# A change to a kernel

A Trainium2 kernel in raw Bass. Each change is traced through the code before it is run; then its result is given, and at the end why.

## The inputs

From the reference program:

~~~python
kernel_name = 'mk_metaformer_d1_conv_nchw128_r2_545e35'
_drawn_inputs = setup_inputs
def setup_inputs(seed: int=0):
    np.random.seed(seed)
    _w = jnp.asarray
    def _rec_inputs():
        import jax
        import jax.numpy as jnp
        _gk = jax.random.key(seed)
        x = -0.000125 + 0.9999 * jax.random.normal(jax.random.fold_in(_gk, 1), (4, 64, 128, 128), jnp.float32)
        return x
    x = _rec_inputs()
    def _L0_conv_setup():
        import jax, jax.numpy as jnp
        import numpy as np
        def _conv1x1(x, W, b):
            return jnp.einsum('oc,bchw->bohw', W, x) + b[None, :, None, None]
        key = jax.random.key(seed)
        ks = jax.random.split(key, 9)
        B, Cin, H, W = (4, 64, 128, 128)
        Ck, Cv = (64, 64)
        s = 0.02
        return {'x': jax.random.normal(ks[0], (B, Cin, H, W), dtype=jnp.float32), 'Wk': jax.random.normal(ks[1], (Ck, Cin), dtype=jnp.float32) * s, 'bk': jax.random.normal(ks[2], (Ck,), dtype=jnp.float32) * s, 'Wq': jax.random.normal(ks[3], (Ck, Cin), dtype=jnp.float32) * s, 'bq': jax.random.normal(ks[4], (Ck,), dtype=jnp.float32) * s, 'Wv': jax.random.normal(ks[5], (Cv, Cin), dtype=jnp.float32) * s, 'bv': jax.random.normal(ks[6], (Cv,), dtype=jnp.float32) * s, 'Wr': jax.random.normal(ks[7], (Cin, Cv), dtype=jnp.float32) * s, 'br': jax.random.normal(ks[8], (Cin,), dtype=jnp.float32) * s, 'head_count': 8}
    _L0_conv_all = _L0_conv_setup()
    _L0_conv_in = {k: v for k, v in _L0_conv_all.items() if k in ('Wk', 'bk', 'Wq', 'bq', 'Wv', 'bv', 'Wr', 'br')}
    del _L0_conv_all
    def _L0_ffn_setup():
        import jax, jax.numpy as jnp
        import numpy as np
        B, N, D, C, E, K = (8, 4096, 64, 64, 8, 2)
        key = jax.random.key(seed)
        k0, k1, k2 = jax.random.split(key, 3)
        x = jax.random.normal(k0, (B, N, D), dtype=jnp.float32)
        router_w = jax.random.normal(k1, (D, E), dtype=jnp.float32) * 0.05
        router_b = jnp.zeros((E,), dtype=jnp.float32)
        expert_w = jax.random.normal(k2, (E, D, C), dtype=jnp.float32) * (1.0 / np.sqrt(D))
        expert_b = jnp.zeros((E, C), dtype=jnp.float32)
        return {'x': x, 'router_w': router_w, 'router_b': router_b, 'expert_w': expert_w, 'expert_b': expert_b}
    _L0_ffn_all = _L0_ffn_setup()
    _L0_ffn_in = {k: v for k, v in _L0_ffn_all.items() if k in ('router_w', 'router_b', 'expert_w', 'expert_b')}
    del _L0_ffn_all
    return {'x': x, 'L0_conv_Wk': _L0_conv_in['Wk'], 'L0_conv_bk': _L0_conv_in['bk'], 'L0_conv_Wq': _L0_conv_in['Wq'], 'L0_conv_bq': _L0_conv_in['bq'], 'L0_conv_Wv': _L0_conv_in['Wv'], 'L0_conv_bv': _L0_conv_in['bv'], 'L0_conv_Wr': _L0_conv_in['Wr'], 'L0_conv_br': _L0_conv_in['br'], 'L0_ffn_router_w': _L0_ffn_in['router_w'], 'L0_ffn_router_b': _L0_ffn_in['router_b'], 'L0_ffn_expert_w': _L0_ffn_in['expert_w'], 'L0_ffn_expert_b': _L0_ffn_in['expert_b']}
def setup_inputs(seed=0):
    import zlib
    import numpy as np
    out = dict(_drawn_inputs(seed))
    spreads = {'L0_ffn_router_b': (0.0, 0.1), 'L0_ffn_expert_b': (0.0, 0.295)}
    factors = {'L0_conv_br': 3.255}
    for name, (base, spread) in spreads.items():
        noise = np.random.default_rng([zlib.crc32(name.encode()), seed]).standard_normal(out[name].shape)
        drawn = base * np.exp(spread * noise) if base else spread * noise
        out[name] = jnp.asarray(drawn.astype(out[name].dtype))
    for name, factor in factors.items():
        out[name] = (out[name] * factor).astype(out[name].dtype)
    return out
~~~

## The kernel

This version passes the check below. Parts that the changes do not touch are left out, as marked.

~~~python
from contextlib import ExitStack
import numpy as np
import concourse.bass as bass
from concourse import mybir
ALU = mybir.AluOpType
ACT = mybir.ActivationFunctionType
AX_X = mybir.AxisListType.X
F32 = mybir.dt.float32
F16 = mybir.dt.float16
BF16 = mybir.dt.bfloat16
P = 128
BATCH, C, HW = 4, 64, 128 * 128
HEADS = 8
E = 8
S = 2
NT = 512
NJ = NT // P
TPB = HW // (S * NT)
TILES = BATCH * TPB
GR = NJ * S
SE = S * E
CHUNKS = E // 2 * S
KIND = 8
LO = 2.0 ** -11
EPS_CONV, EPS_FFN = 1e-6, 1e-5
BIG = 1e30
# ... lines 27 to 32 stand in the diff
    half = np.arange(P) // C
    same = (half[:, None] == half[None, :]).astype(np.float32)
    centre = eye - same / C
# ... lines 36 to 55 left out
def metaformer_block(nc, x, Wk, bk, Wq, bq, Wv, bv, Wr, br, router_w, router_b, expert_w, expert_b,
# ... lines 57 to 59 left out
    with ExitStack() as ctx:
        def sb(name, shape, dt=F32):
            return ctx.enter_context(nc.sbuf_tensor(name, shape, dt))
        def sem(name):
            return ctx.enter_context(nc.semaphore(name))
        k32 = sb("k32", [P, 3 * P + C + 3 + E + S])
        eye = k32[:, 0:P]
# ... lines 67 to 78 left out
        wq_bd = sb("wq_bd", [P, P])
# ... lines 80 to 98 left out
        xin = sb("xin", [P, 2, NT])
        xT = sb("xT", [P, 2, NT])
        sq = sb("sq", [P, 2, NT])
        stat = sb("stat", [P, 7, GR])
        xnT = sb("xnT", [P, 2, NJ, P + 1])
        xn = sb("xn", [P, 2, NT])
        keys = sb("keys", [P, 2, NT])
        kept = sb("kept", [P, TPB * NT])
# ... lines 107 to 111 left out
        x1 = sb("x1", [P, 2, NT])
        lg = sb("lg", [P, TPB * NJ, NLG])
        ssq = sb("ssq", [P, TPB, GR])
        bstat = sb("bstat", [P, 5, TPB * GR])
# ... lines 116 to 127 left out
        bank = [ctx.enter_context(nc.psum_tensor(f"bank{i}", [P, NT], F32)) for i in range(8)]
        bA, bB, bC, bD, bE, bF, bG, bH = bank
# ... lines 130 to 137 left out
        x_in = [sem(f"x_in{i}") for i in range(2)]
        xT_ready = sem("xT_ready")
        xT_copied = sem("xT_copied")
# ... lines 141 to 146 stand in the diff
        xn_copied = sem("xn_copied")
        k_ready = sem("k_ready")
        k_done = sem("k_done")
        q_ready = sem("q_ready")
        q_done = sem("q_done")
        sum_done = sem("sum_done")
        fin_pe = sem("fin_pe")
        fin_dve = sem("fin_dve")
        attn_ready = sem("attn_ready")
        x1_done = sem("x1_done")
        x1_kept = sem("x1_kept")
        x1T_ready = sem("x1T_ready")
        x1_squared = sem("x1_squared")
        lg_ready = sem("lg_ready")
        lg_copied = sem("lg_copied")
        ssq_done = sem("ssq_done")
        dev_done = sem("dev_done")
        gate_dve = sem("gate_dve")
        exp_done = sem("exp_done")
        high_done = sem("high_done")
        low_done = sem("low_done")
        x1d_in = [sem(f"x1d_in{i}") for i in range(2)]
        gT_ready = sem("gT_ready")
        grows_done = sem("grows_done")
        gb_ready = [sem(f"gb_ready{s}") for s in range(S)]
        gb_copied = sem("gb_copied")
        z_dve = sem("z_dve")
        z_pool = sem("z_pool")
        prod_done = sem("prod_done")
        out_done = sem("out_done")
        stored = [sem(f"stored{i}") for i in range(2)]
# ... lines 178 to 186 stand in the diff
        def done(eng, signal, n, more=0):
            eng.wait_ge(signal, n + (more + credit.get(signal.name, 0)))
        def give_credit(eng, *signals):
            for s in signals:
                eng.sem_inc(s, credit[s.name])
# ... lines 192 to 195 left out
        def _(sp):
            count = [0]
            def load(dst, src):
                sp.dma_start(dst, src).then_inc(weights_in, 16)
                count[0] += 1
            def load_x(b, i, u):
                for s in range(S):
                    sp.dma_start(xin[C * s:C * s + C, u, :], x_t[b, s, :, i, :]).then_inc(x_in[u], 16)
            def spread(i, u):
                for s in range(S):
                    for d in range(2):
                        sp.dma_start(x1d[C * d:C * d + C, u, s, :],
                                     kept[C * s:C * s + C, bass.ds(i * NT, NT)]).then_inc(x1d_in[u], 16)
            def store(b, i, u):
                for s in range(S):
                    sp.dma_start(o_t[b, s, :, i, :], osb[C * s:C * s + C, u, :]).then_inc(stored[u], 16)
            give_credit(sp, *stored)
            sp.dma_start(k32[:, :], const32).then_inc(const_in, 16)
# ... lines 214 to 233 left out
            def batch(b, has_next):
                with sp.Fori(0, TPB // 2 - 1) as pair:
                    i = 2 * pair
                    for u in range(2):
                        done(sp, xT_ready, b * TPB + i + u + 1)
                        load_x(b, i + u + 2, u)
                for u in range(2):
                    done(sp, xT_ready, b * TPB + TPB - 1 + u)
                    load_x(b, u, u)
                with sp.Fori(0, TPB // 2 - 1) as pair:
                    i = 2 * pair
# ... lines 245 to 253 stand in the diff
                with sp.Fori(0, TPB // 2 - 1) as pair:
                    i = 2 * pair
                    for u in range(2):
                        t = b * TPB + i + u
                        for s in range(S):
                            done(sp, z_done[s], t * PAIRS + PAIRS)
                        spread(i + u + 2, u)
                        done(sp, out_done, t + 1)
                        store(b, i + u, u)
                for u in range(2):
                    done(sp, out_done, b * TPB + TPB - 1 + u)
                    store(b, TPB - 2 + u, u)
# ... lines 266 to 269 left out
            batch(BATCH - 1, False)
            for u in range(2):
                done(sp, stored[u], 16 * S * TILES // 2)
        def over_experts(a):
# ... lines 274 to 279 stand in the diff
            return g2[:, :, kind, :].unsqueeze(2).to_broadcast([P, 2 * NJ, copies, SE])
        @block.gpsimd
        def _(pool):
# ... lines 283 to 285 left out
            def products(b, i, u):
                t = b * TPB + i + u
                pool.wait_ge(x1d_in[u], b * (32 * TPB) + i * 32 + 64)
                for j in range(PAIRS):
# ... lines 290 to 292 left out
                    pool.tensor_tensor(z[:, c, :], gbs[:, j, :], x1d[:, u, 1, :], ALU.mult).then_inc(z_pool, 1)
            with pool.Fori(0, BATCH) as b:
                with pool.Fori(0, TPB // 2) as pair:
                    for u in range(2):
# ... lines 297 to 354 stand in the diff
                def high(n):
                    act.wait_ge(gate_dve, n * N_GATE + 19)
                    done(act, gT_ready, n)
                    for kind, k0, copies in ((0, 0, 1), (1, 2, 3)):
                        nc.scalar.copy(gT_kinds(k0, copies), gate_copies(kind, copies)).then_inc(high_done, 1)
                def low(n):
                    act.wait_ge(gate_dve, n * N_GATE + 20)
                    for kind, k0, copies in ((0, 1, 1), (1, 5, 3)):
                        nc.scalar.activation(gT_kinds(k0, copies), gate_copies(kind, copies), ACT.Copy,
                                             scale=1.0 / LO).then_inc(low_done, 1)
                def gate_rows(n, t, u):
                    done(act, gT_ready, n + 1)
                    done(act, gb_ready[0], t * PAIRS, -PAIRS)
                    nc.scalar.copy(grows[:, u, :], bB[:, u * (NT // 2):(u + 1) * (NT // 2)].bitcast(F16)
                                   ).then_inc(grows_done, 1)
                def copy_gates(t, *js):
                    for j in js:
# ... lines 372 to 384 stand in the diff
                    copy_gates(t + 1, 0)
                    if has_next:
                        high(n + 1)
                    copy_gates(t + 1, 1)
                    if has_next:
                        low(n + 1)
                    copy_gates(t + 1, 2, 3)
                    if has_next:
                        gate_rows(n + 1, t + 2, 0)
                    if has_second_next:
                        exponent(n + 2)
# ... lines 396 to 405 stand in the diff
            def then(ins, wait=True):
                n_set[0] += 1
                ins.then_inc(set_dve, 1)
# ... lines 409 to 446 left out
            then(dve.tensor_copy(wq_bd[:, :], bB[:, 0:P]), False)
            then(dve.tensor_copy(wvT[:, :], bC[:, 0:C]), False)
            then(dve.tensor_copy(wrT[0:C, :], bD[0:C, 0:C]), False)
            then(dve.tensor_copy(ew[:, :, :].rearrange("p a c -> p (a c)"), bE[:, 0:E // 2 * C]), False)
# ... lines 451 to 486 stand in the diff
                dve.wait_ge(fin_pe, pe_f + 1)
                dve.tensor_tensor(sT_sb[:, :], bF[:, 0:P], same_half, ALU.mult).then_inc(fin_dve, 1)
                dve.wait_ge(fin_pe, pe_f + 2)
                dve.wait_ge(fin_dve, dve_f + 2)
                dve.scalar_tensor_tensor(ctx_sb[:, 1, :], bv_row[:, :], s_sb[:, P:P + 1], bG[:, 0:C],
                                         ALU.mult, ALU.add).then_inc(fin_dve, 1)
                dve.wait_ge(fin_dve, dve_f + 3)
                dve.tensor_tensor(ctx_sb[:, 0, :], ctx_sb[:, 1, :], same_head, ALU.mult).then_inc(fin_dve, 1)
# ... lines 495 to 497 left out
                dve.tensor_tensor(ctxT_sb[:, 1, :], bF[0:C, C:P], ctxT_sb[:, 0, :], ALU.add).then_inc(fin_dve, 1)
# ... lines 499 to 503 left out
                def residual(h, u):
                    t = t0 + h * 2 + u
                    dve.wait_ge(attn_ready, t + 1)
                    dve.wait_ge(x_in[u], b * (32 * TPB) + h * 32 + (16 * TPB + 32))
                    done(dve, lg_ready, t, -1)
                    done(dve, x1_kept, t, -1)
                    dve.scalar_tensor_tensor(x1[:, u, :], attn_bank[u][:, :], br_col[:, 0:1], xin[:, u, :],
                                             ALU.add, ALU.add).then_inc(x1_done, 1)
                def measure(t, i, u):
                    done(dve, x1_squared, t + 1)
                    dve.tensor_reduce(ssq[:, i + u, :], sq[:, u, :].rearrange("p (g c) -> p g c", c=C),
                                      AX_X, ALU.add).then_inc(ssq_done, 1)
# ... lines 516 to 559 stand in the diff
                            if k[0]:
                                dve.wait_ge(gate_dve, own + k[0])
                            k[0] += 1
                            fn().then_inc(gate_dve, 1)
                        return run
                    def choose():
                        dve.wait_ge(exp_done, n + 1)
                        return dve.tensor_tensor(gl[:, :, :], gex[:, :, :], gk[:, 0], ALU.mult)
                    def left():
                        dve.wait_ge(high_done, n * 2 + 2)
                        return dve.tensor_tensor(g2[:, :, :, :], g2[:, :, :, :],
# ... lines 571 to 578 stand in the diff
                    def tied(j):
                        return lambda: dve.scalar_tensor_tensor(gk[:, j], gd[:, j], 0.0, first, ALU.is_ge, ALU.mult)
# ... lines 581 to 585 left out
                    steps = [
# ... lines 587 to 606 left out
                def product(h, u, j, *between):
                    t = t0 + h * 2 + u
                    if j == 0:
                        dve.wait_ge(x1d_in[u], b * (32 * TPB) + h * 64 + 64)
                    c = j * S
                    done(dve, gb_ready[0], t * PAIRS + j + 1)
                    done(dve, prod_done, t * CHUNKS, c + 1 - CHUNKS)
                    dve.tensor_tensor(z[:, c, :], gb_bank[0][j % 2][:, :], x1d[:, u, 0, :],
                                      ALU.mult).then_inc(z_dve, 1)
                    for step in between:
                        step()
                def result(h, u, *between):
                    t = t0 + h * 2 + u
                    done(dve, prod_done, t * CHUNKS + CHUNKS)
                    done(dve, stored[u], b * (16 * TPB) + h * 32)
                    dve.tensor_tensor(osb[:, u, :], out_bank[u][:, :], kept[:, bass.ds(h * (2 * NT) + u * NT, NT)],
                                      ALU.add).then_inc(out_done, 1)
                    for step in between:
                        step()
                def pair_of_tiles(h, now, ahead, has_next):
                    g, f = now or [lambda: None] * N_GATE, ahead or [lambda: None] * N_GATE
                    product(h, 0, 1, *g[10:13])
                    product(h, 0, 2, *g[13:16])
                    product(h, 0, 3, *g[16:19])
                    product(h, 1, 0, *g[19:20])
                    result(h, 0)
                    product(h, 1, 1, *f[0:2])
                    product(h, 1, 2, *f[2:4])
                    product(h, 1, 3, *f[4:6])
# ... lines 636 to 651 stand in the diff
                for j in range(NJ):
                    ins = pe.transpose(dst[:, j * P:(j + 1) * P], src[:, j * step:j * step + P], identity)
                return ins
# ... lines 655 to 659 left out
            pe.transpose(bB[:, 0:P], w_cen[:, 1, :], eye)
            pe.transpose(bC[:, 0:C], w_cen[0:C, 2, :], eye[0:C, 0:C])
            pe.transpose(bD[0:C, 0:C], w_nat[0:C, 3, 0:C], eye[0:C, 0:C])
# ... lines 663 to 680 stand in the diff
                    pe.matmul(bC[:, :], ones16[:, :], bk_rows[:, :, :].rearrange("p g c -> p (g c)"),
                              start=True, stop=False, skip_group_check=True)
                    for j in range(NJ):
                        ins = pe.matmul(bC[:, j * P:(j + 1) * P], xn[:, u, j * P:(j + 1) * P], wk_bd[:, :],
# ... lines 685 to 691 stand in the diff
                        ins = pe.matmul(bE[:, 0:P + 1], keys[:, u, j * P:(j + 1) * P], xnT[:, u, j, :],
# ... lines 693 to 708 stand in the diff
                keys_queries(t, 0)
                turn_back(t + 1, 1)
# ... lines 711 to 715 left out
                pe.transpose(bF[:, 0:P], s_sb[:, 0:P], eye).then_inc(fin_pe, 1)
# ... lines 717 to 719 left out
                pe.transpose(bF[:, 0:P], ctx_sb[:, :, :].rearrange("p a c -> p (a c)"), eye).then_inc(fin_pe, 1)
# ... lines 721 to 724 left out
                def attend(t, i, u):
                    done(pe, x1_done, t, -1)
                    pe.matmul(attn_bank[u][:, :], att[:, :], kept[:, bass.ds(i * NT, NT)],
                              start=True, stop=True).then_inc(attn_ready, 1)
                def route(t, u):
                    done(pe, x1_done, t + 1)
                    done(pe, x1_squared, t)
                    turned(bA, x1[:, u, :], eye).then_inc(x1T_ready, 1)
                    done(pe, lg_copied, t)
                    for j in range(NJ):
                        ins = pe.matmul(bC[:, j * P:(j + 1) * P], x1[:, u, j * P:(j + 1) * P], rw_bd[:, :],
                                        start=True, stop=True)
                    ins.then_inc(lg_ready, 1)
# ... lines 738 to 743 left out
                        route(t0 + i + u, u)
                attend(t0 + TPB - 1, TPB - 1, 1)
# ... lines 746 to 752 stand in the diff
                    ins.then_inc(gT_ready, 1)
                def broadcast(t, u, j, s):
                    if s == 1 and j == 0:
                        done(pe, grows_done, t + 1)
# ... lines 757 to 763 stand in the diff
                              skip_group_check=True)
# ... lines 765 to 770 stand in the diff
                            elif has_next:
                                broadcast(t + 1, 1 - u, j + AHEAD - PAIRS, s)
                        for s in range(S):
                            done(pe, z_done[s], t * PAIRS + j + 1)
                            pe.matmul(out_bank[u][C * s:C * s + C, :], ew[:, j, :], z[:, j * S + s, :], start=False,
                                      stop=(j == PAIRS - 1), skip_group_check=True).then_inc(prod_done, 1)
# ... lines 777 to 781 left out
                    for s in (1, 0):
                        broadcast(t0, 0, j, s)
# ... lines 784 to 791 stand in the diff
def kernel(**inputs):
    import numpy as _np
# ... lines 794 to 810 left out
~~~

## The check

Each version is built for the chip and then run in the instruction-level simulator with its race detector on. The run must end, and the outputs must be finite and agree with the reference within bounds. A version can fail by a data race, a semaphore race, a deadlock, NaN or inf, wrong values, a read of memory that it has not written, or a refusal by the build. The simulator fills memory that was never written with NaN and refuses most reads of bytes that still belong to an earlier tile. The race detector takes semaphore waits and drains, with what follows from them, as order. Queue order serves between TensorE's matmuls and transposes, except in the row-tile case below; on another engine it does not order a compute instruction's write after an earlier compute instruction's read, whatever the distance. It also counts as data races, when nothing orders them, two engines on one PSUM bank and 32-partition quadrant, reads included; two matmuls from different row tiles of one tiling mode into one bank and quadrant; and two Pool instructions in which different Q7 cores both read or both write the same 16 partitions, the cores being counted from each operand's start partition. A wait on an engine's compute instruction covers its earlier compute instructions. Most reads of SBUF or PSUM bytes last written under another tensor's name are refused, padding included.

## Change 1, to the kernel above

~~~diff
--- before.py
+++ after.py
@@ -27,6 +27,7 @@
 PG = 2 * GR
 PAIRS = E // 2
 AHEAD = 2
+EARLY = 6
 NLG = SE + S
 def constants():
     eye = np.eye(P, dtype=np.float32)
@@ -141,6 +142,8 @@
         xT_squared = sem("xT_squared")
         stat_own = sem("stat_own")
         norm_own = sem("norm_own")
+        norm_log = sem("norm_log")
+        dev_log = sem("dev_log")
         dev_root = sem("dev_root")
         norm_done = sem("norm_done")
         xn_ready = sem("xn_ready")
@@ -178,9 +181,9 @@
         credit = {norm_done: 2, sum_done: 2, q_ready: 2, lg_ready: 2, x1_kept: 2, x1_done: 2, ssq_done: 2,
                   out_done: 2, grows_done: 2, xT_squared: 1, xn_copied: 1, k_done: 1, q_done: 1, x1_squared: 1,
                   lg_copied: 1, gT_ready: 1, stored[0]: 16, stored[1]: 16,
-                  z_dve: PAIRS, gb_copied: PAIRS, z_pool: PAIRS, prod_done: CHUNKS, gb_ready[0]: 2 * PAIRS}
+                  z_dve: PAIRS, gb_copied: PAIRS, z_pool: PAIRS, prod_done: CHUNKS, gb_ready[0]: 2 * PAIRS, low_done: 2}
         credit = {s.name: n for s, n in credit.items()}
-        N_FIN_PE, N_FIN_DVE, N_STAT, N_DEV = 4, 9, 6, 7
+        N_FIN_PE, N_FIN_DVE, N_STAT, N_DEV = 4, 9, 8, 6
         N_GATE = 20
         N_SET_CEN, N_SET_DVE = 14, 36
         N_LOADS = S * (7 + KIND - 2) + 4
@@ -245,9 +248,10 @@
                     for u in range(2):
                         done(sp, x1_done, b * TPB + i + u + 1)
                         load_x(b, i + u + 2, u)
-                done(sp, x1_kept, b * TPB + TPB)
+                done(sp, x1_kept, b * TPB + 2)
                 for u in range(2):
                     spread(u, u)
+                done(sp, x1_kept, b * TPB + TPB)
                 if has_next:
                     for u in range(2):
                         load_x(b + 1, u, u)
@@ -274,6 +278,7 @@
             return a.unsqueeze(2).to_broadcast([P, PG, E])
         def by_half(a):
             return a.rearrange("p (a s) e -> p a s e", s=S)
+        part_groups = [slice(0, EARLY * GR), slice(EARLY * GR, TPB * GR)]
         def gT_kinds(k0, copies):
             return gT[:, :, k0 * SE:(k0 + copies) * SE].rearrange("p a (k r) -> p a k r", k=copies)
         def gate_copies(kind, copies):
@@ -297,58 +302,59 @@
                         products(b, 2 * pair, u)
         @block.scalar
         def _(act):
-            give_credit(act, x1_kept, grows_done, gb_copied, xT_squared, xn_copied, k_done, q_done, x1_squared)
+            give_credit(act, x1_kept, grows_done, gb_copied, xT_squared, xn_copied, k_done, q_done, x1_squared, low_done)
             act.wait_ge(weights_in, 16 * N_LOADS)
-            with act.Fori(0, BATCH) as b:
-                def take_x(t, u):
-                    act.wait_ge(xT_ready, t + 1)
-                    done(act, norm_done, t, -1)
-                    nc.scalar.copy(xT[:, u, :], bA[:, :]).then_inc(xT_copied, 1)
-                    nc.scalar.activation(sq[:, u, :], bA[:, :], ACT.Square, scale=C ** -0.5).then_inc(xT_squared, 1)
-                def root(t):
-                    act.wait_ge(stat_own, t * N_STAT + N_STAT)
-                    done(act, norm_done, t)
-                    nc.scalar.activation(stat[:, 6, :], stat[:, 5, :], ACT.Sqrt).then_inc(norm_own, 1)
-                def take_xn(t, u):
-                    act.wait_ge(xn_ready, t + 1)
-                    done(act, q_ready, t, -1)
-                    nc.scalar.copy(xn[:, u, :], bB[:, :]).then_inc(xn_copied, 1)
-                def take_kq(t, u, i):
+            def take_x(t, u):
+                act.wait_ge(xT_ready, t + 1)
+                done(act, norm_done, t, -1)
+                nc.scalar.copy(xT[:, u, :], bD[:, :]).then_inc(xT_copied, 1)
+                nc.scalar.activation(sq[:, u, :], bD[:, :], ACT.Square, scale=C ** -0.5).then_inc(xT_squared, 1)
+            def root(t):
+                act.wait_ge(stat_own, t * N_STAT + 5)
+                done(act, norm_done, t)
+                nc.scalar.activation(stat[:, 5, :], stat[:, 4, :], ACT.Ln).then_inc(norm_log, 1)
+                act.wait_ge(norm_log, t + 1)
+                nc.scalar.activation(stat[:, 6, :], stat[:, 5, :], ACT.Exp, scale=-0.5).then_inc(norm_own, 1)
+            def take_xn(t, u):
+                act.wait_ge(xn_ready, t + 1)
+                done(act, q_ready, t, -1)
+                nc.scalar.copy(xn[:, u, :], bB[:, :]).then_inc(xn_copied, 1)
+            def batch(b, has_next):
+                t0 = b * TPB
+                n0 = b * (TPB // 2)
+                def take_kq(i, u):
+                    t = t0 + i + u
                     act.wait_ge(k_ready, t + 1)
                     done(act, sum_done, t, -1)
                     nc.scalar.activation(keys[:, u, :], bC[:, :], ACT.Relu).then_inc(k_done, 1)
                     done(act, q_ready, t + 1)
-                    nc.scalar.activation(kept[:, bass.ds(i * NT, NT)], bD[:, :], ACT.Relu,
+                    nc.scalar.activation(kept[:, bass.ds((i + u) * NT, NT)], bA[:, :], ACT.Relu,
                                          bias=bq_col[:, 0:1]).then_inc(q_done, 1)
-                t0 = b * TPB
-                take_x(t0, 0)
-                root(t0)
-                take_x(t0 + 1, 1)
-                take_xn(t0, 0)
                 with act.Fori(0, TPB // 2 - 1) as pair:
                     i = 2 * pair
                     for u in range(2):
-                        root(t0 + i + u + 1)
-                        take_kq(t0 + i + u, u, i + u)
                         take_x(t0 + i + u + 2, u)
+                        take_kq(i, u)
+                        root(t0 + i + u + 2)
                         take_xn(t0 + i + u + 1, 1 - u)
-                root(t0 + TPB - 1)
-                take_kq(t0 + TPB - 2, 0, TPB - 2)
+                take_kq(TPB - 2, 0)
                 take_xn(t0 + TPB - 1, 1)
-                take_kq(t0 + TPB - 1, 1, TPB - 1)
-                with act.Fori(0, TPB // 2) as pair:
-                    i = 2 * pair
-                    for u in range(2):
-                        t = t0 + i + u
-                        done(act, x1_done, t + 1)
-                        done(act, attn_ready, t + 1)
-                        nc.scalar.copy(kept[:, bass.ds((i + u) * NT, NT)], x1[:, u, :]).then_inc(x1_kept, 1)
-                        act.wait_ge(x1T_ready, t + 1)
-                        done(act, ssq_done, t, -1)
-                        nc.scalar.activation(sq[:, u, :], bA[:, :], ACT.Square, scale=C ** -0.5).then_inc(x1_squared, 1)
-                act.wait_ge(dev_done, b * N_DEV + 4)
-                nc.scalar.activation(bstat[:, 4, :], bstat[:, 3, :], ACT.Sqrt).then_inc(dev_root, 1)
-                n0 = b * (TPB // 2)
+                take_kq(TPB - 2, 1)
+                def keep(i, u):
+                    t = t0 + i + u
+                    done(act, x1_done, t + 1)
+                    done(act, attn_ready, t + 1)
+                    nc.scalar.copy(kept[:, bass.ds((i + u) * NT, NT)], x1[:, u, :]).then_inc(x1_kept, 1)
+                    act.wait_ge(x1T_ready, t + 1)
+                    done(act, ssq_done, t, -1)
+                    nc.scalar.activation(sq[:, u, :], bA[:, :], ACT.Square, scale=C ** -0.5).then_inc(x1_squared, 1)
+                def dev_roots(part):
+                    g = part_groups[part]
+                    n = 2 * b + part
+                    act.wait_ge(dev_done, n * N_DEV + 3)
+                    nc.scalar.activation(bstat[:, 3, g], bstat[:, 2, g], ACT.Ln).then_inc(dev_log, 1)
+                    act.wait_ge(dev_log, n + 1)
+                    nc.scalar.activation(bstat[:, 4, g], bstat[:, 3, g], ACT.Exp, scale=-0.5).then_inc(dev_root, 1)
                 def exponent(n):
                     act.wait_ge(gate_dve, n * N_GATE + 4)
                     nc.scalar.activation(gex[:, :, :], gd[:, 0], ACT.Exp).then_inc(exp_done, 1)
@@ -372,13 +378,19 @@
                         act.wait_ge(gb_ready[1], t * PAIRS + j + 1)
                         done(act, z_pool, t * PAIRS, j + 1 - PAIRS)
                         nc.scalar.copy(gbs[:, j, :], gb_bank[1][j % 2][:, :]).then_inc(gb_copied, 1)
-                exponent(n0)
-                high(n0)
+                with act.Fori(0, EARLY // 2) as pair:
+                    for u in range(2):
+                        keep(2 * pair, u)
+                dev_roots(0)
+                for i in range(EARLY, TPB):
+                    keep(i - i % 2, i % 2)
+                    if i == EARLY + 3:
+                        exponent(n0)
+                    if i == EARLY + 7:
+                        high(n0)
                 low(n0)
                 gate_rows(n0, t0, 0)
                 gate_rows(n0, t0 + 1, 1)
-                copy_gates(t0, 0, 1)
-                exponent(n0 + 1)
                 def pair_of_tiles(h, has_next, has_second_next):
                     n, t = n0 + h, t0 + h * 2
                     copy_gates(t, 2, 3)
@@ -396,10 +408,33 @@
                     if has_next:
                         copy_gates(t + 2, 0, 1)
                         gate_rows(n + 1, t + 3, 1)
+                copy_gates(t0, 0, 1)
+                dev_roots(1)
+                exponent(n0 + 1)
                 with act.Fori(0, TPB // 2 - 2) as pair:
                     pair_of_tiles(pair, True, True)
                 pair_of_tiles(TPB // 2 - 2, True, False)
-                pair_of_tiles(TPB // 2 - 1, False, False)
+                if not has_next:
+                    pair_of_tiles(TPB // 2 - 1, False, False)
+                else:
+                    t, n = t0 + TPB - 2, t0 + TPB
+                    copy_gates(t, 2, 3)
+                    copy_gates(t + 1, 0)
+                    take_x(n, 0)
+                    copy_gates(t + 1, 1, 2)
+                    root(n)
+                    copy_gates(t + 1, 3)
+                    take_x(n + 1, 1)
+                    take_xn(n, 0)
+                    root(n + 1)
+            take_x(0, 0)
+            root(0)
+            take_x(1, 1)
+            take_xn(0, 0)
+            root(1)
+            with act.Fori(0, BATCH - 1) as b:
+                batch(b, True)
+            batch(BATCH - 1, False)
         @block.vector
         def _(dve):
             n_set = [0]
@@ -451,36 +486,45 @@
             then(dve.tensor_copy(rw_bd[:, :], bF[:, 0:P]))
             then(dve.tensor_copy(rw_bd[:, SE:NLG], half_mean))
             assert n_set[0] == N_SET_DVE, n_set[0]
-            with dve.Fori(0, BATCH) as b:
+            def newton(out, root, variance, work):
+                return [lambda: dve.scalar_tensor_tensor(work[0], root, -0.5, root, ALU.mult, ALU.mult),
+                        lambda: dve.tensor_tensor(work[1], work[0], variance, ALU.mult),
+                        lambda: dve.scalar_tensor_tensor(out, work[1], 1.5, root, ALU.add, ALU.mult)]
+            def measure_x(t, u):
+                own = t * N_STAT
+                dve.wait_ge(xT_copied, t + 1)
+                dve.tensor_reduce(stat[:, 0, :], xT[:, u, :].rearrange("p (g c) -> p g c", c=C),
+                                  AX_X, ALU.add).then_inc(stat_own, 1)
+                dve.wait_ge(stat_own, own + 1)
+                dve.scalar_tensor_tensor(stat[:, 1, :], stat[:, 0, :], 1.0 / C ** 2, stat[:, 0, :],
+                                         ALU.mult, ALU.mult).then_inc(stat_own, 1)
+                done(dve, xT_squared, t + 1)
+                dve.tensor_reduce(stat[:, 2, :], sq[:, u, :].rearrange("p (g c) -> p g c", c=C),
+                                  AX_X, ALU.add).then_inc(stat_own, 1)
+                dve.wait_ge(stat_own, own + 3)
+                dve.tensor_tensor(stat[:, 3, :], stat[:, 2, :], stat[:, 1, :], ALU.subtract).then_inc(stat_own, 1)
+                dve.wait_ge(stat_own, own + 4)
+                dve.tensor_scalar(stat[:, 4, :], stat[:, 3, :], 0.0, EPS_CONV, ALU.max, ALU.add).then_inc(stat_own, 1)
+            def normalise(t, u):
+                own = t * N_STAT
+                dve.wait_ge(norm_own, t + 1)
+                for k, step in enumerate(newton(stat[:, 5, :], stat[:, 6, :], stat[:, 4, :], (stat[:, 0, :], stat[:, 1, :]))):
+                    if k:
+                        dve.wait_ge(stat_own, own + 5 + k)
+                    step().then_inc(stat_own, 1)
+                dve.wait_ge(stat_own, own + N_STAT)
+                done(dve, sum_done, t, -1)
+                dve.tensor_tensor(xnT[:, u, :, 0:P].rearrange("p j (s c) -> p j s c", s=S),
+                                  xT[:, u, :].rearrange("p (j s c) -> p j s c", j=NJ, s=S),
+                                  stat[:, 5, :].rearrange("p (j s) -> p j s", s=S).unsqueeze(3)
+                                  .to_broadcast([P, NJ, S, C]), ALU.mult).then_inc(norm_done, 1)
+            def batch(b, has_next):
                 t0 = b * TPB
-                with dve.Fori(0, TPB // 2) as pair:
-                    i = 2 * pair
-                    for u in range(2):
-                        t = t0 + i + u
-                        own = t * N_STAT
-                        groups = xT[:, u, :].rearrange("p (g c) -> p g c", c=C)
-                        dve.wait_ge(xT_copied, t + 1)
-                        dve.tensor_reduce(stat[:, 0, :], groups, AX_X, ALU.add).then_inc(stat_own, 1)
-                        dve.wait_ge(stat_own, own + 1)
-                        dve.scalar_tensor_tensor(stat[:, 1, :], stat[:, 0, :], 1.0 / C ** 2, stat[:, 0, :],
-                                                 ALU.mult, ALU.mult).then_inc(stat_own, 1)
-                        done(dve, xT_squared, t + 1)
-                        dve.tensor_reduce(stat[:, 2, :], sq[:, u, :].rearrange("p (g c) -> p g c", c=C),
-                                          AX_X, ALU.add).then_inc(stat_own, 1)
-                        dve.wait_ge(stat_own, own + 3)
-                        dve.tensor_tensor(stat[:, 3, :], stat[:, 2, :], stat[:, 1, :],
-                                          ALU.subtract).then_inc(stat_own, 1)
-                        dve.wait_ge(stat_own, own + 4)
-                        dve.tensor_scalar(stat[:, 4, :], stat[:, 3, :], 0.0, EPS_CONV, ALU.max,
-                                          ALU.add).then_inc(stat_own, 1)
-                        dve.wait_ge(stat_own, own + 5)
-                        dve.reciprocal(stat[:, 5, :], stat[:, 4, :]).then_inc(stat_own, 1)
-                        dve.wait_ge(norm_own, t + 1)
-                        done(dve, sum_done, t, -1)
-                        dve.tensor_tensor(xnT[:, u, :, 0:P].rearrange("p j (s c) -> p j s c", s=S),
-                                          xT[:, u, :].rearrange("p (j s c) -> p j s c", j=NJ, s=S),
-                                          stat[:, 6, :].rearrange("p (j s) -> p j s", s=S).unsqueeze(3)
-                                          .to_broadcast([P, NJ, S, C]), ALU.mult).then_inc(norm_done, 1)
+                with dve.Fori(0, TPB // 2 - 1) as pair:
+                    for u in range(2):
+                        t = t0 + 2 * pair + u + 2
+                        measure_x(t, u)
+                        normalise(t, u)
                 dve_f, pe_f = b * N_FIN_DVE, b * N_FIN_PE
                 done(dve, sum_done, t0 + TPB)
                 dve.tensor_copy(s_sb[:, :], bE[:, 0:P + 1]).then_inc(fin_dve, 1)
@@ -516,44 +560,39 @@
                     done(dve, lg_ready, t + 1)
                     dve.tensor_copy(lg[:, bass.ds((i + u) * NJ, NJ), :],
                                     bC[:, :].rearrange("p (j n) -> p j n", j=NJ)[:, :, 0:NLG]).then_inc(lg_copied, 1)
-                residual(0, 0)
-                with dve.Fori(0, TPB // 2 - 1) as pair:
-                    i = 2 * pair
-                    for u in range(2):
-                        residual(pair + u, 1 - u)
-                        measure(t0 + i + u, i, u)
-                residual(TPB // 2 - 1, 1)
-                for u in range(2):
-                    measure(t0 + TPB - 2 + u, TPB - 2, u)
-                dev = b * N_DEV
-                mean = lg[:, :, SE:NLG]
-                done(dve, ssq_done, t0 + TPB)
-                done(dve, lg_copied, t0 + TPB)
-                dve.tensor_tensor(bstat[:, 0, :].rearrange("p (a s) -> p a s", s=S), mean, mean,
-                                  ALU.mult).then_inc(dev_done, 1)
-                dve.wait_ge(dev_done, dev + 1)
-                dve.tensor_tensor(bstat[:, 1, :], ssq[:, :, :].rearrange("p t g -> p (t g)"), bstat[:, 0, :],
-                                  ALU.subtract).then_inc(dev_done, 1)
-                dve.wait_ge(dev_done, dev + 2)
-                dve.tensor_scalar(bstat[:, 2, :], bstat[:, 1, :], 0.0, EPS_FFN, ALU.max,
-                                  ALU.add).then_inc(dev_done, 1)
-                dve.wait_ge(dev_done, dev + 3)
-                dve.reciprocal(bstat[:, 3, :], bstat[:, 2, :]).then_inc(dev_done, 1)
-                dve.wait_ge(dev_root, b + 1)
-                dve.scalar_tensor_tensor(bstat[:, 0, :], bstat[:, 4, :], -0.5, bstat[:, 4, :],
-                                         ALU.mult, ALU.mult).then_inc(dev_done, 1)
-                dve.wait_ge(dev_done, dev + 5)
-                dve.tensor_tensor(bstat[:, 1, :], bstat[:, 0, :], bstat[:, 2, :], ALU.mult).then_inc(dev_done, 1)
-                dve.wait_ge(dev_done, dev + 6)
-                dve.scalar_tensor_tensor(bstat[:, 4, :], bstat[:, 1, :], 1.5, bstat[:, 4, :],
-                                         ALU.add, ALU.mult).then_inc(dev_done, 1)
-                dve.wait_ge(dev_done, dev + 7)
+                def deviations(part):
+                    g = part_groups[part]
+                    tiles = slice(0, EARLY) if part == 0 else slice(EARLY, TPB)
+                    n = 2 * b + part
+                    mean = lg[:, tiles.start * NJ:tiles.stop * NJ, SE:NLG]
+                    k = [0]
+                    def step(fn):
+                        def run():
+                            if k[0] == 3:
+                                dve.wait_ge(dev_root, n + 1)
+                            elif k[0]:
+                                dve.wait_ge(dev_done, n * N_DEV + k[0])
+                            else:
+                                done(dve, ssq_done, t0 + tiles.stop)
+                                done(dve, lg_copied, t0 + tiles.stop)
+                            k[0] += 1
+                            fn().then_inc(dev_done, 1)
+                        return run
+                    steps = [
+                        lambda: dve.tensor_tensor(bstat[:, 0, g].rearrange("p (a s) -> p a s", s=S), mean, mean,
+                                                  ALU.mult),
+                        lambda: dve.tensor_tensor(bstat[:, 1, g], ssq[:, tiles, :].rearrange("p t g -> p (t g)"),
+                                                  bstat[:, 0, g], ALU.subtract),
+                        lambda: dve.tensor_scalar(bstat[:, 2, g], bstat[:, 1, g], 0.0, EPS_FFN, ALU.max, ALU.add),
+                        *newton(bstat[:, 3, g], bstat[:, 4, g], bstat[:, 2, g], (bstat[:, 0, g], bstat[:, 1, g]))]
+                    assert len(steps) == N_DEV
+                    return [step(fn) for fn in steps]
                 def gate_steps(h, taken=0):
                     n = b * (TPB // 2) + h
                     own = n * N_GATE
                     first = first_wins.unsqueeze(1).to_broadcast([P, PG, E])
                     kinds = g2[:, :, :, :].rearrange("p a k (s e) -> p a k s e", s=S)
-                    over_dev = by_half(over_experts(bstat[:, 4, bass.ds(h * PG, PG)]))
+                    over_dev = by_half(over_experts(bstat[:, 3, bass.ds(h * PG, PG)]))
                     k = [taken]
                     def step(fn):
                         def run():
@@ -571,8 +610,7 @@
                                                  gT[:, :, :].rearrange("p a (k r) -> p a k r", r=SE)[:, :, 0:3:2, :],
                                                  ALU.subtract)
                     def scale():
-                        if not (isinstance(h, int) and h == 0):
-                            dve.wait_ge(low_done, n * 2)
+                        done(dve, low_done, n * 2)
                         return dve.tensor_tensor(by_half(gl[:, :, :]),
                                                  lg[:, bass.ds(h * (2 * NJ), 2 * NJ), 0:SE]
                                                  .rearrange("p a (s e) -> p a s e", s=S), over_dev, ALU.mult)
@@ -636,16 +674,53 @@
                     if has_next:
                         product(h + 1, 0, 0, *f[6:8])
                     result(h, 1, *f[8:10])
-                for step in gate_steps(0):
+                residual(0, 0)
+                with dve.Fori(0, EARLY // 2) as pair:
+                    i = 2 * pair
+                    for u in range(2):
+                        residual(pair + u, 1 - u)
+                        measure(t0 + i + u, i, u)
+                early, late = deviations(0), deviations(1)
+                g, f = gate_steps(0), gate_steps(1)
+                for step in early[0:3]:
                     step()
-                product(0, 0, 0)
-                for step in gate_steps(1)[0:10]:
+                between = [early[3:], g[0:3], g[3:6], g[6:9], g[9:12], g[12:15], g[15:18], g[18:19], g[19:] + f[0:2],
+                           f[2:5]]
+                for i in range(EARLY, TPB):
+                    if i + 1 < TPB:
+                        residual((i + 1) // 2, (i + 1) % 2)
+                    measure(t0 + i, i - i % 2, i % 2)
+                    for step in between[i - EARLY]:
+                        step()
+                for step in late[0:3] + f[5:10]:
                     step()
+                product(0, 0, 0, *late[3:])
                 with dve.Fori(0, TPB // 2 - 2) as pair:
-                    now = gate_steps(pair + 1, 10)
-                    pair_of_tiles(pair, now, gate_steps(pair + 2), True)
+                    pair_of_tiles(pair, gate_steps(pair + 1, 10), gate_steps(pair + 2), True)
                 pair_of_tiles(TPB // 2 - 2, gate_steps(TPB // 2 - 1, 10), None, True)
-                pair_of_tiles(TPB // 2 - 1, None, None, False)
+                h, n = TPB // 2 - 1, t0 + TPB
+                for j in range(1, PAIRS):
+                    product(h, 0, j)
+                product(h, 1, 0)
+                result(h, 0)
+                if has_next:
+                    measure_x(n, 0)
+                product(h, 1, 1)
+                product(h, 1, 2)
+                if has_next:
+                    normalise(n, 0)
+                product(h, 1, 3)
+                if has_next:
+                    measure_x(n + 1, 1)
+                result(h, 1)
+                if has_next:
+                    normalise(n + 1, 1)
+            for u in range(2):
+                measure_x(u, u)
+                normalise(u, u)
+            with dve.Fori(0, BATCH - 1) as b:
+                batch(b, True)
+            batch(BATCH - 1, False)
         @block.tensor
         def _(pe):
             def turned(dst, src, identity, step=P):
@@ -663,18 +738,18 @@
             pe.matmul(bE[:, 0:E // 2 * C], centre, ew_nat[:, :, :].rearrange("p a c -> p (a c)"), start=True, stop=True)
             pe.matmul(bF[:, 0:P], centre, rw_nat[:, :], start=True, stop=True).then_inc(set_pe, 1)
             pe.wait_ge(set_dve, N_SET_DVE)
-            with pe.Fori(0, BATCH) as b:
+            def turn_x(b, h, u):
+                pe.wait_ge(x_in[u], b * (32 * TPB) + h * 32 + 32)
+                done(pe, xT_squared, b * TPB + h * 2 + u)
+                turned(bD, xin[:, u, :], eye).then_inc(xT_ready, 1)
+            def turn_back(t, u):
+                done(pe, norm_done, t + 1)
+                done(pe, xn_copied, t)
+                for j in range(NJ):
+                    ins = pe.transpose(bB[:, j * P:(j + 1) * P], xnT[:, u, j, 0:P], eye)
+                ins.then_inc(xn_ready, 1)
+            def batch(b, has_next):
                 t0 = b * TPB
-                def turn_x(h, u):
-                    pe.wait_ge(x_in[u], b * (32 * TPB) + h * 32 + 32)
-                    done(pe, xT_squared, t0 + h * 2 + u)
-                    turned(bA, xin[:, u, :], eye).then_inc(xT_ready, 1)
-                def turn_back(t, u):
-                    done(pe, norm_done, t + 1)
-                    done(pe, xn_copied, t)
-                    for j in range(NJ):
-                        ins = pe.transpose(bB[:, j * P:(j + 1) * P], xnT[:, u, j, 0:P], eye)
-                    ins.then_inc(xn_ready, 1)
                 def keys_queries(t, u):
                     done(pe, xn_copied, t + 1)
                     done(pe, k_done, t)
@@ -685,7 +760,7 @@
                                         start=False, stop=(j == NJ - 1), skip_group_check=True)
                     ins.then_inc(k_ready, 1)
                     done(pe, q_done, t)
-                    pe.matmul(bD[:, :], wq_bd[:, :], xn[:, u, :], start=True, stop=True).then_inc(q_ready, 1)
+                    pe.matmul(bA[:, :], wq_bd[:, :], xn[:, u, :], start=True, stop=True).then_inc(q_ready, 1)
                 def sums(t, u, last):
                     done(pe, k_done, t + 1)
                     for j in range(NJ):
@@ -693,16 +768,13 @@
                                         start=False, stop=(last and j == NJ - 1), skip_group_check=True)
                     ins.then_inc(sum_done, 1)
                 done(pe, out_done, t0)
-                turn_x(0, 0)
-                turn_x(0, 1)
                 pe.matmul(bE[:, 0:P + 1], ones16[:, :], zeros16[:, :], start=True, stop=False, skip_group_check=True)
-                turn_back(t0, 0)
                 with pe.Fori(0, TPB // 2 - 1) as pair:
                     i = 2 * pair
                     for u in range(2):
                         t = t0 + i + u
+                        turn_x(b, pair + 1, u)
                         keys_queries(t, u)
-                        turn_x(pair + 1, u)
                         turn_back(t + 1, 1 - u)
                         sums(t, u, False)
                 t = t0 + TPB - 2
@@ -746,7 +818,7 @@
                 for u in range(2):
                     route(t0 + TPB - 2 + u, u)
                 def turn_gates(h):
-                    pe.wait_ge(low_done, b * TPB + h * 2 + 2)
+                    done(pe, low_done, b * TPB + h * 2 + 2)
                     done(pe, grows_done, t0 + h * 2)
                     for j in range(2 * NJ):
                         ins = pe.transpose(bB[:, j * C:(j + 1) * C].bitcast(F16), gT[:, j, :], eye16[:, :])
@@ -757,7 +829,7 @@
                     done(pe, gates_read[s], t * PAIRS, j - 1)
                     pe.matmul(gb_bank[s][j % 2][:, :], sel[:, j * S + s, :], grows[:, u, :],
                               start=True, stop=True).then_inc(gb_ready[s], 1)
-                def experts(h, u, has_next, turn):
+                def experts(h, u, has_next, turn, beside={}):
                     t = t0 + h * 2 + u
                     done(pe, out_done, t, -1)
                     pe.matmul(out_bank[u][:, :], eb_rows[:, :], grows[:, u, :], start=True, stop=False,
@@ -765,6 +837,8 @@
                     for j in range(PAIRS):
                         if turn and j == 1:
                             turn_gates(h + 1)
+                        if j in beside:
+                            beside[j]()
                         for s in (1, 0):
                             if j + AHEAD < PAIRS:
                                 broadcast(t, u, j + AHEAD, s)
@@ -784,8 +858,17 @@
                 with pe.Fori(0, TPB // 2 - 1) as pair:
                     experts(pair, 0, True, False)
                     experts(pair, 1, True, True)
-                experts(TPB // 2 - 1, 0, True, False)
-                experts(TPB // 2 - 1, 1, False, False)
+                first_x = {u: lambda u=u: turn_x(b + 1, 0, u) for u in range(2)} if has_next else {}
+                experts(TPB // 2 - 1, 0, True, False, {2: first_x[0]} if has_next else {})
+                experts(TPB // 2 - 1, 1, False, False, {1: first_x[1]} if has_next else {})
+                if has_next:
+                    turn_back(t0 + TPB, 0)
+            for u in range(2):
+                turn_x(0, 0, u)
+            turn_back(0, 0)
+            with pe.Fori(0, BATCH - 1) as b:
+                batch(b, True)
+            batch(BATCH - 1, False)
 _INS = ['x', 'L0_conv_Wk', 'L0_conv_bk', 'L0_conv_Wq', 'L0_conv_bq', 'L0_conv_Wv', 'L0_conv_bv', 'L0_conv_Wr',
         'L0_conv_br', 'L0_ffn_router_w', 'L0_ffn_router_b', 'L0_ffn_expert_w', 'L0_ffn_expert_b']
 _OUTS = [((BATCH, C, 128, 128), 'float32')]
~~~

### Trace

1. The diff, in order.
   - Constant `EARLY = 6`; new semaphores `norm_log`, `dev_log`; credit `low_done: 2`; `N_STAT` 8, `N_DEV` 6.
   - SP: `spread(u, u)` moves to `x1_kept` of two tiles.
   - ACT: `take_x` reads bD, queries are read from bA, Ln and Exp replace Sqrt, `keep` and `dev_roots` are split in two parts, and the next batch's head enters the tail.
   - DVE: `newton`, `measure_x`, `normalise`, `deviations(part)`; gate steps are woven between measures; `over_dev` reads bstat row 3.
   - PE: x transposes go to bD, queries to bA; `turn_x` sits inside `experts`, `turn_back` at its end.

2. Statistics counts. `measure_x` raises stat_own five times and `newton` three, giving 8 = N_STAT. `root` waits t*8+5 and `norm_done` of t tiles, so row 5 is free for Ln. Exp waits `norm_log` t+1. Newton steps wait own+6 and own+7, and the multiply waits own+8. The value is root*(1.5 - 0.5*root²*v), with root = exp(-0.5 ln v). The next tile rewrites row 0 only after the own+8 wait. Rows 0..6 fit the seven rows of `stat`. This part closes.

3. Does the first loop hang? For t=0, ACT does take_x(2), take_kq(0), root(2), take_xn(1). PE does turn_x(2), keys_queries(0), turn_back(1), sums(0). Tiles 0 and 1 are already normalised, so turn_back(1) passes. normalise(2) needs sum_done of one tile, which follows sums(0). A middle trip t=6 has the same shape. At t=13, take_x(15) is last and the tail takes tiles 14 and 15. There is no cycle.

4. Batch seam, b=0, n=16. PE issues turn_x(16) in tile 14 at j=2; x_in[0] was loaded before the expert stores began. ACT takes it after copy_gates(15, 0), whose broadcast follows turn_x(16). turn_x(17) waits for 17 squares and precedes broadcast (15, 3). ACT root(16) needs measure_x(16), which follows result(7, 0) and needs only tile 14's products. copy_gates(15, 3), take_x(17), measure_x(17), result(7, 1), turn_back(16), take_xn(16) and root(17) then run in dependency order. No hang.

5. Buffers at the seam. sq[:, 0] is rewritten by take_x(16); its last DVE reader, measure(14), is covered by `dev_roots(1)`, whose dev_done wait follows `ssq_done` of 16. xnT[0] waits for sum_done of tile 14. bB's last gate reader is covered by `grows_done` in the broadcast of tile 15. The early spread overwrites x1d after SP has waited for all earlier `out_done`, which implies every product. All are ordered.

6. Early gates and possible hangs. exponent(0) comes after keep(9) and needs g[3], done at i=8. high(0) comes after keep(13) and needs gate_dve 19, given by g[18] at i=13. g[19] at i=14 waits for high. f's scale waits for low(0), after keep(15), which needs residual(15), issued at the top of i=14. It passes. f[5:10] may need exponent(1), which follows dev_roots(1), served by late[0:3] issued just before. It passes too.

7. Who orders bstat row 3? `early[3:]` runs in `between[0]`, at i=6. Its last step writes bstat[:, 3, 0:48] and raises dev_done to 6. `between[1] = g[0:3]` runs at i=7. `over_dev` is `bstat[:, 3, ...]`, read by `scale`. The removed block ended with `dve.wait_ge(dev_done, dev + 7)` before any gate step. The new `step` in `deviations` waits only before each of its six steps, at most for n*6+5.

8. Can another wait cover that write? The step list is left out, but scale makes gl, which later steps such as `choose` overwrite, so it comes at the front. It waits only `done(dve, low_done, n*2)`, for the previous gates; at n=0 that is just the credit of 2. With k=0 there is no gate_dve wait.
   - residual(8) waits attn_ready of 9, lg_ready of 7 and x1_kept of 7. attend(8) itself waits x1_done of 7. These lead back to DVE instructions no later than residual(7), issued ahead of `early[3:]`.
   - measure(7) waits x1_squared of 8 and lg_ready of 8. Keep(7) needs residual(7), and route(7) needs lg_copied of 7, from measure(6). Both were issued before `early[3:]`.
   - No printed wait implies dev_done 6.

9. Does the queue serve instead? Three DVE instructions stand between writer and reader. The Trainium skill's VectorE page says the pipeline DRAIN does not make a same-engine read after write safe, though one intervening op removed the stale read when measured. The check names semaphore waits and drains as order and grants queue order to TensorE. By that rule the read races the write, although the simulated value may be right.

10. Late half. late[5] writes columns 48..127 after product(0, 0, 0). Gate h=3 reads them after g[11] has waited gate_dve past g[10], issued after late[5]. This half is covered, which sets the early half apart.

11. bC at the expert start. low(0) needs g[19], issued at i=14, while measure(15) copies bC at i=15. By the printed waits alone, PE may therefore leave turn_gates(0) without lg_copied of 16. The bank table and the lines before the first broadcasts are left out, so whether bC is written there at once cannot be settled.

12. Other new operands. Ln and Exp run on SBUF tiles, and bD and bA are full [P, 512] banks. Whether bD is free during the experts lies in the left-out bank table. q_done before route's first write to bA likewise rests on left-out lines.

13. Weighing. No hang or numeric fault appears. The missing wait between early[5] and the first gate step is present on every schedule, and the bC reuse is only possible. The forecast is a data race on bstat row 3, with doubt over how strictly a distant same-engine read after write is judged.

Verdict before the run: it fails with a data race (chance of passing: 36 in 100).

### Result

The version failed with a data race.

~~~text
RaceCondition: Single-core race (core 0)
READ(bstat) without proper synchronization with prior op WRITE(bstat) which is DVE instruction #217, but this READ is only synchronized with DVE instructions through #216.
Prior Instruction I-2014 : DVE TensorScalarPtr wait:S[dev_done]>=R[DVE_tmp_2011] out=[dt.float32@bstat_set+384:[[640, 128], [1, 48]]] in=[dt.float32@bstat_set+128:[[640, 128], [1, 48]], 1.5, dt.float32@bstat_set+512:[[640, 128], [1, 48]]] op0=AluOpType.add reverse0=False op1=AluOpType.mult reverse1=False apply_transpose=False is_tensor_scalar_addr=False is_scalar_tensor_tensor=True is_tensor_tensor_scan=False negate_second_output=False  update:S[dev_done]++1
Current Instruction I-2035 : DVE TensorTensor wait:S[low_done]>=R[DVE_tmp_2032] out=[dt.float32@gl_set:[[128, 128], [1, 128]]] in=[dt.float32@lg_set:[[1152, 128], [18, 8], [1, 16]], dt.float32@bstat_set+384:[[640, 128], [1, 16], [0, 8]]] op=AluOpType.mult  update:S[gate_dve]++1
~~~

## Trying a fix

Step 7 found it: I-2014, DVE instruction #217, is `early[5]` writing bstat at +384, row 3; I-2035 is `scale`, synchronized only through #216. Gate 0 needs dev_done of `(2*b + 1) * N_DEV`. Step 11's bC reuse likely lacks order too: PE needs lg_copied of `t0 + TPB`.

~~~diff
--- before.py
+++ after.py
@@ -611,4 +611,6 @@
                                                  ALU.subtract)
                     def scale():
+                        if isinstance(h, int) and h == 0:
+                            dve.wait_ge(dev_done, b * (2 * N_DEV) + N_DEV)
                         done(dve, low_done, n * 2)
                         return dve.tensor_tensor(by_half(gl[:, :, :]),
@@ -818,4 +820,5 @@
                 for u in range(2):
                     route(t0 + TPB - 2 + u, u)
+                done(pe, lg_copied, t0 + TPB)
                 def turn_gates(h):
                     done(pe, low_done, b * TPB + h * 2 + 2)
~~~

In batch b the sixth early step brings dev_done to 12*b + 6, the awaited count, and `early[3:]` precedes gate 0 in the queue, so no hang arises. Later gates inherit the order through gate_dve. `measure` of tile 15 needs nothing from `turn_gates(0)`, so the PE wait also ends. Remaining risk: bD's use during the experts and the q_done order before bA's reuse rest on left-out lines, and the first race may have hidden another. Chance of passing: 76 in 100.

The patched version passed the check.

The run confirms that gate 0's wait closes the race on `bstat`; the patched version was not run on a chip. The wait in `scale` cures the fault and keeps the interleaving. The `lg_copied` wait rests on a guess at the left-out bank table, is not proven by a joint run, and may be more order than needed. The first wait could also stand after `between[0]`, in the measure loop.

## Why change 1 failed

The rule, from the check: a DVE read of a DVE write needs a semaphore wait or drain, and queue order is not enough. The old kernel closed the chain with `dve.wait_ge(dev_done, dev + 7)` before any gate step; the split into `deviations(part)` dropped it.

Whether a chip reads the stale value was not tried. The VectorE page of the Trainium skill measured that one intervening DVE op removes such a stale read. Three stand here, so likely only the checker objects, though that measurement is no guarantee.

The trace in hindsight. The forecast was right: steps 7, 8 and 9 decided the case and hold. Step 8 placed `scale` at the front by inference, since the step list is left out; the message confirms it. Step 10 argued that the late half was already covered through `gate_dve`; the patched version adds no wait there and passes, which bears it out for the check. Step 11's doubt over bC stays open: the patched version adds a wait at that place.

To carry over. When a same-engine chain is cut into steps that each wait only for their predecessor, check that a semaphore wait or a drain, direct or through other waits, still orders the first consumer after the last step, above all where the removed block ended in such a wait.
